# A change to a kernel

A Trainium2 kernel in raw Bass. Each change is traced through the code before it is run; then its result is given, and at the end why.

## The inputs

The reference program's inputs, by name, type and shape:

~~~text
x: float32 [16, 256, 256]
ctx_1024: float32 [16, 256, 256]
L0_attn_Wqkv: float32 [256, 768]
L0_attn_Wproj: float32 [256, 256]
L0_attn_lambda_q1: float32 [128]
L0_attn_lambda_k1: float32 [128]
L0_attn_lambda_q2: float32 [128]
L0_attn_lambda_k2: float32 [128]
L0_xattn_w_q: float32 [256, 256]
L0_xattn_w_k: float32 [256, 256]
L0_xattn_w_v: float32 [256, 256]
L0_xattn_w_o: float32 [256, 256]
L0_xattn_b_o: float32 [256]
L0_ffn_sg_w: float32 [512, 256]
L0_ffn_su_w: float32 [512, 256]
L0_ffn_sd_w: float32 [256, 512]
L0_ffn_router_w: float32 [8, 256]
L0_ffn_routing_bias: float32 [8]
L0_ffn_wg: float32 [8, 512, 256]
L0_ffn_wu: float32 [8, 512, 256]
L0_ffn_wd: float32 [8, 256, 512]
L1_attn_in_proj_w: float32 [1288, 256]
L1_attn_conv_w: float32 [768, 1, 4]
L1_attn_conv_b: float32 [768]
L1_attn_norm_w: float32 [512]
L1_attn_out_proj_w: float32 [256, 512]
L1_attn_dt_bias: float32 [8]
L1_attn_A_log: float32 [8]
L1_attn_D_param: float32 [8]
L1_xattn_Wq: float32 [256, 256]
L1_xattn_bq: float32 [256]
L1_xattn_Wk: float32 [256, 256]
L1_xattn_bk: float32 [256]
L1_xattn_Wv: float32 [256, 256]
L1_xattn_bv: float32 [256]
L1_xattn_Wo: float32 [256, 256]
L1_xattn_bo: float32 [256]
L1_ffn_wi_w: float32 [1024, 256]
L1_ffn_wo_w: float32 [256, 1024]
L1_ffn_lora_As: float32 [8, 16, 256]
L1_ffn_lora_Bs: float32 [8, 1024, 16]
L1_ffn_top_k_indices: int32 [2]
L1_ffn_top_k_values: float32 [2]
~~~

## The kernel

This version passes the check below. Parts that the changes do not touch are left out, as marked.

~~~python
import math
from contextlib import ExitStack
import numpy as np
import concourse.bass as bass
import concourse.mybir as mybir
from concourse.alu_op_type import AluOpType as ALU
ACT = mybir.ActivationFunctionType
AX = mybir.AxisListType
F32 = mybir.dt.float32
F32R = mybir.dt.float32r
BF16 = mybir.dt.bfloat16
I32 = mybir.dt.int32
U32 = mybir.dt.uint32
P = 128
B = 16
# ... lines 16 to 23 left out
class Step:
    def __init__(self, j, c, count=B):
        self.j, self.c, self.count = j, c, count
    def at(self, d=0):
        return self.j * 2 + (self.c + d)
    def nth(self, d=0):
        return self.j + (self.c + d) // 2
    def parity(self, d=0):
        return (self.c + d) % 2
    def has(self, d):
        return not isinstance(self.j, int) or 0 <= self.at(d) < self.count
    def done(self, d=0):
        if isinstance(self.j, int):
# ... lines 37 to 56 left out
    def sb(self, name, shape, dt=F32):
        return self.stack.enter_context(self.nc.sbuf_tensor(f"{self.stage}_{name}", shape, dt))
# ... lines 59 to 81 left out
class RowNorm:
    def __init__(self, m, x_in, x_out, y_done):
# ... lines 84 to 89 left out
        self.gate, self.var_eps, self.rstd = m.sb("gate", [P, 1]), m.sb("var_eps", [P, QT]), m.sb("rstd", [P, QT])
# ... lines 91 to 107 left out
    def residual(self, dve, st, d, banks, row_scale=None):
# ... lines 109 to 113 left out
        for q in range(QT):
            if row_scale is None:
                last = dve.tensor_tensor(self.r[:, q, :], banks[q], self.x_res[p][:, q, :], ALU.add)
            else:
                last = dve.scalar_tensor_tensor(self.r[:, q, :], banks[q], row_scale[:, q:q + 1],
                                                self.x_res[p][:, q, :], ALU.mult, ALU.add)
# ... lines 120 to 124 left out
        dve.memset(self.gate[:], 0.0)
# ... lines 126 to 128 left out
        dve.tensor_scalar(self.var_eps[:], self.mv[:, :, 1], EPS, None, ALU.add).then_inc(self.eps_ready, 1)
# ... lines 130 to 144 left out
def cross_attention(nc, stage, x_in, x_out, ctx_t, weights, biases, bias_cols, consts, causal):
# ... lines 146 to 151 left out
    with ExitStack() as stack:
# ... lines 153 to 187 left out
        gate = m.sb("gate", [P, 1])
# ... lines 189 to 443 left out
        def _(act):
# ... lines 445 to 467 left out
            def load_row(st, d, tile):
                p = st.parity(d)
                act.wait_ge(maxT_kept, st.at(d) * 2 + tile + 1)
                for ab in range(2):
                    at = ab * HALF + TERMS
                    row = q_stack[p][at:at + 1, tile * 4:(tile + 1) * 4, :].bitcast(F32)
                    act.dma_start(row.rearrange("o c (q t) -> o (c q) t", q=QT),
# ... lines 475 to 540 left out
        def _(dve):
# ... lines 542 to 572 left out
            def norm_rows(st):
# ... lines 574 to 578 left out
                dve.tensor_tensor(r[:].rearrange("p q d -> p (q d)"), misc[:],
                                  x_res[p][:].rearrange("p q d -> p (q d)"), ALU.add).then_inc(r_ready, 1)
# ... lines 581 to 584 left out
                dve.memset(gate[:], 0.0)
# ... lines 586 to 588 left out
                dve.tensor_scalar(var_eps[:], mv[:, :, 1], EPS, None, ALU.add).then_inc(eps_ready, 1)
# ... lines 590 to 612 left out
        def _(pool):
# ... lines 614 to 619 left out
            zero = pool.to_reg(0.0) if causal else None
# ... lines 621 to 629 left out
            def mask_probs(st, i):
# ... lines 631 to 633 left out
                pool.affine_select(diagonal, diagonal, [[0, 2], [0, 2], [1, P]], ALU.is_ge, zero, base=0,
# ... lines 635 to 645 left out
            def pad_v(st):
# ... lines 647 to 650 left out
                for par in range(2):
                    for k in range(QT):
                        src, bias = (z.rearrange("p (h a e) -> p h a e", a=2, e=HD)[:, :, par, :]
                                     for z in (v_full[:, k, :], bvo[:, 0, :]))
                        last = pool.tensor_tensor(v_pad[p][:, k, :, par, par, :], src, bias, ALU.add)
# ... lines 656 to 660 left out
            def body(st):
                for i in range(PAIRS):
# ... lines 663 to 675 left out
                    if i == 5 and st.has(-1):
                        p = st.parity(-1)
                        pool.wait_ge(res_loaded[p], (st.nth(-1) + 1) * 16)
                        for q in range(QT):
                            last = pool.tensor_tensor(x_res[p][:, q, :], x_res[p][:, q, :], bvo[:, 1, :], ALU.add)
# ... lines 681 to 686 left out
def self_attention(nc, stage, x_in, x_out, weights, w_out, lambdas, coef_parts, lambda_init, consts, aside):
# ... lines 688 to 693 left out
    with ExitStack() as stack:
# ... lines 695 to 740 left out
        gate = m.sb("gate", [P, 1])
# ... lines 742 to 1128 left out
        def _(dve):
# ... lines 1130 to 1133 left out
            dve.tensor_reduce(lam_sum[:], lam_mul[:], AX.X, ALU.add).then_inc(lam_step, 1)
# ... lines 1135 to 1141 left out
            dve.tensor_scalar(lam[:, 1:2], lam[:, 0:1], lambda_init, None, ALU.add).then_inc(lam_step, 1)
            dve.wait_ge(lam_step, 4)
            dve.scalar_tensor_tensor(coef[:], parts[:, 1:2], lam[:, 1:2], parts[:, 0:1],
                                     ALU.mult, ALU.add).then_inc(lam_step, 1)
# ... lines 1146 to 1172 left out
            def norm_rows(st):
# ... lines 1174 to 1178 left out
                dve.tensor_tensor(r[:].rearrange("p q d -> p (q d)"), misc[:],
                                  x_res[p][:].rearrange("p q d -> p (q d)"), ALU.add).then_inc(r_ready, 1)
# ... lines 1181 to 1184 left out
                dve.memset(gate[:], 0.0)
# ... lines 1186 to 1188 left out
                dve.tensor_scalar(var_eps[:], mv[:, :, 1], EPS, None, ALU.add).then_inc(eps_ready, 1)
# ... lines 1190 to 1217 left out
        def _(pool):
# ... lines 1219 to 1223 left out
            zero = pool.to_reg(0.0)
            def mask_probs(st, d, i):
# ... lines 1226 to 1228 left out
                pool.affine_select(diagonal, diagonal, [[0, 2], [0, 2], [1, P]], ALU.is_ge, zero, base=0,
# ... lines 1230 to 1240 left out
            def pad_v(st):
# ... lines 1242 to 1245 left out
                for par in range(2):
                    zeros = v_pad[p][:, :, par, 1 - par, :]
                    pool.tensor_tensor(v_pad[p][:, :, par, par, :], v_nat[:], zeros,
                                       ALU.add).then_inc(v_padded, 1)
# ... lines 1250 to 1265 left out
            def split_q(st, part):
                pool.wait_ge(qhi_ready, 2 * st.done(3) - 1 + part)
                at = slice(2 * part, 2 * part + 2)
                pool.tensor_tensor(q_split[:, 1, :, at, :], q_full[:, :, at, :], q_split[:, 0, :, at, :].bitcast(F32),
                                   ALU.subtract).then_inc(qlo_ready, 1)
            def body(st):
                for i in range(PAIRS):
                    d, pair = now(st, i)
                    if st.has(d):
                        mask_probs(st, d, pair)
                    if i in (0, 4, 8, 12) and st.has(0):
                        part_o(st, 0, i // 4)
                    if i in (6, 8) and st.has(3):
                        split_q(st, i // 2 - 3)
                    if i == 4 and st.has(-1):
                        pool.wait_ge(eps_ready, st.done(-1))
                        pool.tensor_tensor(rstd[:], var_eps[:], neg_half[:], ALU.pow).then_inc(rstd_ready, 1)
                    if i == 10 and st.has(2):
                        pad_v(st)
                    if i in (1, 9) and st.has(1):
                        sort_q(st, 1 + i // 4)
                    if i == 15 and st.has(2):
                        sort_k(st)
                    if i == 11 and st.has(3):
                        pool.wait_ge(khi_ready, st.done(3))
                        pool.tensor_tensor(k_split[:, 1, :], k_full[:], k_split[:, 0, :].bitcast(F32),
                                           ALU.subtract).then_inc(klo_ready, 1)
            run(pool, body)
NE, TOP, FF = 8, 2, 512
TILE = 256
TQ = TILE // P
SHARED = B * S // TILE
ROUTED = B * S * TOP // TILE + NE - 1
ALL_TILES = ROUTED + SHARED
DEPTH = B * S // TILE
def mixture_of_experts(nc, stage, x_tiles, x_out, prefilled, swdge, router, router_bias, experts_in, experts_out,
                       tables, consts):
    NT = B * QT
    slot0 = SHARED * TILE
    y_tiles = nc.dram_tensor(f"{stage}_y_tiles", (ALL_TILES * TILE, D), F32, kind="Internal").ap()
    with ExitStack() as outer:
        keep = Memory(nc, outer, stage + "k")
        slot = [keep.sb(f"slot{k}", [P, NT], U32) for k in range(TOP)]
        weight = [keep.sb(f"weight{k}", [P, NT]) for k in range(TOP)]
        x_in = x_tiles[0:slot0, :]
        expert_tiles(nc, stage + "e", x_in, x_tiles, y_tiles, slot, weight, router, router_bias, experts_in,
                     experts_out, tables, consts, prefilled, swdge[0:2], swdge[2:4], swdge[4])
        combine(nc, stage + "c", x_in, x_out, y_tiles, slot, weight, swdge[5:8])
def expert_tiles(nc, stage, x_in, x_tiles, y_tiles, slot, weight, router, router_bias, experts_in, experts_out,
                 tables, consts, prefilled, in_loaded, out_loaded, scattered):
    NT = B * QT
    WT = FF // P
    PAIRS = WT // 2
    WIN, WOUT = 2 * KT * FF, WT * D
    GROUP = 4
    SCANS = B
    with ExitStack() as stack:
        m = Memory(nc, stack, stage)
        x_tok = m.sb("x_tok", [P, NT, D])
        ident = m.sb("ident", [P, P])
        rw = m.sb("rw", [P, KT, NE])
        bias = m.sb("bias", [P, NE])
        table = m.sb("table", [P, 4 * P])
        before, ones = table[:, 0:P], table[:, P:2 * P]
        falling = table[:, 2 * P:2 * P + NE]
        steps = table[:, 2 * P + NE:2 * P + NE + DEPTH]
        tile_no = table[:, 2 * P + NE + DEPTH:2 * P + NE + DEPTH + ROUTED]
        part_no = table[:, 3 * P:3 * P + 1]
        scan = [m.sb(f"scan{i}", [P, KT, S]) for i in range(2)]
        full = lambda name: m.sb(name, [P, NT, NE])
        logit, mag, low, e_mag, e_low, den, prob = (full(n) for n in ("logit", "mag", "low", "e_mag", "e_low",
                                                                       "den", "prob"))
        hit, key, rest, both, mine, place = (full(n) for n in ("hit", "key", "rest", "both", "mine", "place"))
        sel = [full(f"sel{k}") for k in range(TOP)]
        total = [full(f"total{i}") for i in range(2)]
        own = full("own")
        top = [m.sb(f"top{k}", [P, NT]) for k in range(TOP)]
        slot_f = m.sb("slot_f", [P, NT])
        pick, den2, rden = m.sb("pick", [P, NT]), m.sb("den2", [P, NT]), m.sb("rden", [P, NT])
        over = m.sb("over", [P, NE, DEPTH])
        ends = [m.sb(f"ends{i}", [P, NE]) for i in range(2)]
# ... lines 1347 to 1355 stand in the diff
        in_lo = [m.sb(f"in_lo{i}", [P, WIN], F32R) for i in range(2)]
        out_hi = [m.sb(f"out_hi{i}", [P, WOUT], F32R) for i in range(2)]
        out_lo = [m.sb(f"out_lo{i}", [P, WOUT], F32R) for i in range(2)]
        x_t = [m.sb(f"x_t{i}", [P, TQ, D]) for i in range(2)]
        x_hi = [m.sb(f"x_hi{i}", [P, KT, TILE], F32R) for i in range(2)]
        x_lo = [m.sb(f"x_lo{i}", [P, KT, TILE], F32R) for i in range(2)]
        silu = [m.sb(f"silu{i}", [P, 2 * TILE]) for i in range(PAIRS)]
        h = [m.sb(f"h{i}", [P, 2 * TILE]) for i in range(PAIRS)]
        h_hi = [[m.sb(f"h_hi{i}{f}", [P, 2, TILE], F32R) for f in range(PAIRS)] for i in range(2)]
        h_lo = [[m.sb(f"h_lo{i}{f}", [P, 2, TILE], F32R) for f in range(PAIRS)] for i in range(2)]
        y = [m.sb(f"y{i}", [P, TQ, D]) for i in range(2)]
        xT_ps = m.ps("xT_ps")
        g_ps = [m.ps(f"g_ps{i}") for i in range(PAIRS)]
        u_ps = [m.ps(f"u_ps{i}") for i in range(PAIRS)]
        y_ps = [m.ps(f"y_ps{i}") for i in range(2)]
        route_ps = m.ps("route_ps")
        logit_ps, prefix_ps = route_ps[:, 0:NT * NE], route_ps[:, NT * NE:2 * NT * NE]
        total_ps = logit_ps
        loaded, raw_loaded = m.sem("loaded"), m.sem("raw_loaded")
        x_there = m.sems("x_there", B // GROUP)
        scan_done, scan_kept, logit_done = m.sem("scan_done"), m.sem("scan_kept"), m.sem("logit_done")
        logit_ready, mag_ready, exp_ready = m.sem("logit_ready"), m.sem("mag_ready"), m.sem("exp_ready")
        low_ready = m.sem("low_ready")
        both_ready, prefix_done, step_done = m.sem("both_ready"), m.sem("prefix_done"), m.sem("step_done")
        slot_ready, zero_set = m.sem("slot_ready"), m.sem("zero_set")
        gate_set = m.sem("gate_set")
        row_ready, rows_named = m.sem("row_ready"), m.sem("rows_named")
        inhi_ready = m.sem("inhi_ready")
        inlo_ready = m.sem("inlo_ready")
        outhi_ready, outlo_ready = m.sem("outhi_ready"), m.sem("outlo_ready")
        x_loaded, stored = m.sems("x_loaded"), m.sems("stored")
        xT_done, xhi_ready, xlo_ready = m.sem("xT_done"), m.sem("xhi_ready"), m.sem("xlo_ready")
        gu_done, silu_ready, h_ready = m.sem("gu_done"), m.sem("silu_ready"), m.sem("h_ready")
        hhi_ready, hlo_ready, down_done = m.sem("hhi_ready"), m.sem("hlo_ready"), m.sem("down_done")
        y_kept = m.sem("y_kept")
        x_rows = x_tiles.rearrange("(i q p) d -> i p q d", q=TQ, p=P)
        y_rows = y_tiles.rearrange("(i q p) d -> i p q d", q=TQ, p=P)
        run = lambda eng, body: batches(eng, body, -1, ALL_TILES + 1, SHARED + 3, 4, ALL_TILES)
        block = m.block()
        def shared(st, d=0):
            return isinstance(st.j, int) and st.at(d) < SHARED
        def sets(st, d=0):
            n = st.at(d) - SHARED + 2
            return min(max(n, 1), ROUTED + 1) if isinstance(st.j, int) else n
        def turn(st, d=0):
            return st.nth(d) - SHARED // 2 + 1
        def buffer(st, d=0):
            return 0 if shared(st, d) else 1 - st.parity(d)
        def fresh(st, d=0):
            return st.has(d) and not shared(st, d)
        def gate_cols(t, k, f):
            return t[:, k * FF + f * P:k * FF + (f + 1) * P]
        def up_cols(t, k, f):
            return t[:, (KT + k) * FF + f * P:(KT + k) * FF + (f + 1) * P]
        @block.sync
        def _(sp):
            for dst, src in ((ident[:], consts["ident"]), (rw[:], router), (bias[:], router_bias.partition_broadcast(P)),
                             (table[:], tables)):
                sp.dma_start(dst, src).then_inc(loaded, 16)
            xs = x_in.rearrange("(g q p) d -> g p q d", q=GROUP * QT, p=P)
            for g in range(B // GROUP):
                sp.dma_start(x_tok[:, g * GROUP * QT:(g + 1) * GROUP * QT, :], xs[g]).then_inc(x_there[g], 16)
                if g == 0:
                    sp.dma_start(in_raw[0][:], experts_in[0:P, :]).then_inc(raw_loaded, 16)
                    sp.dma_start(out_raw[0][:], experts_out[0:P, :]).then_inc(raw_loaded, 16)
            def body(st):
                if fresh(st, 2):
                    if fresh(st):
                        sp.wait_ge(xT_done, st.done(0))
                    elif st.at(2) == SHARED:
                        sp.wait_ge(scattered, TOP * NT * 16)
                    n = st.parity(2)
                    sp.dma_start(x_t[n][:], x_rows[st.at(2)]).then_inc(x_loaded[n], 16)
                if st.has(-2):
                    p = st.parity(0)
                    sp.wait_ge(y_kept, st.done(-2))
                    sp.dma_start(y_rows[st.at(-2)], y[p][:]).then_inc(stored[p], 16)
            run(sp, body)
            for p in range(2):
                sp.wait_ge(stored[p], (ALL_TILES + 1 - p) // 2 * 16)
        @block.tensor
        def _(pe):
# ... lines 1438 to 1465 left out
            def transpose_x(st):
                p = st.parity(1)
                if shared(st, 1):
                    source = x_tok[:, QT * st.at(1):QT * st.at(1) + QT, :]
                else:
                    pe.wait_ge(x_loaded[p], turn(st, 1) * 16)
# ... lines 1472 to 1479 left out
            def expand(st, f):
                p, w, n = st.parity(0), buffer(st), st.at(0) * PAIRS + f
                if f == 0:
                    pe.wait_ge(xhi_ready, st.done(0))
                    pe.wait_ge(xlo_ready, st.done(0))
                    pe.wait_ge(inlo_ready, sets(st))
# ... lines 1486 to 1496 left out
            def contract(st, f):
                p, w, n = st.parity(-1), buffer(st, -1), st.at(-1) * PAIRS + f
                pe.wait_ge(hhi_ready, n + 1)
                pe.wait_ge(hlo_ready, n + 1)
                if f == 0:
                    pe.wait_ge(outlo_ready, sets(st, -1))
# ... lines 1503 to 1513 left out
            def body(st):
                for f in range(PAIRS):
# ... lines 1516 to 1519 left out
                    if f == 0 and shared(st) and st.at(0) == 1:
# ... lines 1521 to 1525 left out
        def _(act):
            for b in range(SCANS):
# ... lines 1528 to 1532 left out
                if b == 7:
                    act.wait_ge(raw_loaded, 32)
                    nc.scalar.activation(in_hi[0][:], in_raw[0][:], ACT.Identity).then_inc(inhi_ready, 1)
# ... lines 1536 to 1544 left out
            def split_in(st):
                p = buffer(st, 1)
                act.wait_ge(in_loaded[p], 16 * turn(st, 1))
                act.wait_ge(gu_done, 2 * PAIRS * st.done(-1))
                nc.scalar.activation(in_hi[p][:], in_raw[p][:], ACT.Identity).then_inc(inhi_ready, 1)
            def split_out(st):
                p = buffer(st)
                act.wait_ge(out_loaded[p], 16 * turn(st))
                act.wait_ge(down_done, PAIRS * st.done(-2))
                nc.scalar.activation(out_hi[p][:], out_raw[p][:], ACT.Identity).then_inc(outhi_ready, 1)
            def body(st):
                p = st.parity(0)
                for f in range(PAIRS):
                    if f == 0 and fresh(st, 1):
# ... lines 1559 to 1567 left out
                    if f == 1 and fresh(st):
# ... lines 1569 to 1578 left out
                        nc.scalar.activation(h_hi[p][f][:].rearrange("p j s -> p (j s)"), h[f][:],
                                             ACT.Identity).then_inc(hhi_ready, 1)
            run(act, body)
        @block.vector
        def _(dve):
            steps_done = [0]
            def then(instruction):
                instruction.then_inc(step_done, 1)
                steps_done[0] += 1
                dve.wait_ge(step_done, steps_done[0])
            by_token = lambda t: t[:].unsqueeze(2).broadcast_to([P, NT, NE])
            by_expert = lambda ap: ap.unsqueeze(1).broadcast_to([P, NT, NE])
            doubled = lambda n: [1 << i for i in range(n.bit_length() - 1)]
            def score_experts():
                dve.wait_ge(logit_done, SCANS)
                dve.tensor_tensor(logit[:], logit_ps.rearrange("p (c e) -> p c e", e=NE),
                                  by_expert(bias[:]), ALU.add).then_inc(logit_ready, 1)
                dve.wait_ge(logit_ready, 1)
                dve.tensor_scalar(low[:], logit[:], 0.0, None, ALU.min).then_inc(low_ready, 1)
                dve.wait_ge(exp_ready, 2)
                then(dve.tensor_scalar(den[:], e_mag[:], 1.0, None, ALU.add))
                then(dve.reciprocal(mag[:], den[:]))
                then(dve.tensor_tensor(prob[:], e_low[:], mag[:], ALU.mult))
            def choose(k):
                if k:
                    then(dve.scalar_tensor_tensor(rest[:], sel[0][:], -2.0, prob[:], ALU.mult, ALU.add))
                source = (prob, rest)[k]
                then(dve.tensor_reduce(top[k][:], source[:], AX.X, ALU.max))
                then(dve.tensor_tensor(hit[:], source[:], by_token(top[k]), ALU.is_equal))
                then(dve.tensor_tensor(key[:], hit[:], by_expert(falling), ALU.mult))
                then(dve.tensor_reduce(pick[:], key[:], AX.X, ALU.max))
                then(dve.tensor_tensor(sel[k][:], key[:], by_token(pick), ALU.is_equal))
                if k == TOP - 1:
                    dve.tensor_tensor(both[:], sel[0][:], sel[1][:], ALU.add).then_inc(both_ready, 1)
            def weigh():
                then(dve.tensor_tensor(den2[:], top[0][:], top[1][:], ALU.add))
                then(dve.reciprocal(rden[:], den2[:]))
                for k in range(TOP):
                    then(dve.tensor_tensor(weight[k][:], top[k][:], rden[:], ALU.mult))
            def sum_before(src, shift):
                dst = total[0] if src is not total[0] else total[1]
                dve.tensor_copy(dst[:, 0:shift, :], src[:, 0:shift, :]).then_inc(step_done, 1)
                steps_done[0] += 1
                then(dve.tensor_tensor(dst[:, shift:, :], src[:, shift:, :], src[:, 0:NT - shift, :], ALU.add))
                return dst
            def count_chunks():
                dve.wait_ge(prefix_done, 1)
                then(dve.tensor_copy(own[:].rearrange("p c e -> p (c e)"), total_ps))
                src = own
                for shift in doubled(NT):
                    src = sum_before(src, shift)
                return src
            def start_experts(src):
                chosen = src[:, NT - 1, :]
                then(dve.tensor_tensor(over[:], chosen.unsqueeze(2).broadcast_to([P, NE, DEPTH]),
                                       steps.unsqueeze(1).broadcast_to([P, NE, DEPTH]), ALU.is_gt))
                then(dve.tensor_reduce(tiles[:], over[:], AX.X, ALU.add))
                end = tiles
                for shift in doubled(NE):
                    dst = ends[0] if end is not ends[0] else ends[1]
                    dve.tensor_copy(dst[:, 0:shift], end[:, 0:shift]).then_inc(step_done, 1)
                    steps_done[0] += 1
                    then(dve.tensor_tensor(dst[:, shift:], end[:, shift:], end[:, 0:NE - shift], ALU.add))
                    end = dst
                then(dve.tensor_tensor(start[:], end[:], tiles[:], ALU.subtract))
                then(dve.tensor_scalar(start[:], start[:], float(TILE), float(SHARED * TILE), ALU.mult, ALU.add))
                return end
            def place_choices(src):
                then(dve.tensor_tensor(place[:], src[:], own[:], ALU.subtract))
                then(dve.tensor_tensor(place[:], place[:], by_expert(start[:]), ALU.add))
                then(dve.tensor_tensor(place[:], place[:], prefix_ps.rearrange("p (c e) -> p c e", e=NE), ALU.add))
                for k in range(TOP):
                    then(dve.tensor_tensor(mine[:], sel[k][:], place[:], ALU.mult))
                    then(dve.tensor_reduce(slot_f[:], mine[:], AX.X, ALU.add))
                    dve.tensor_copy(slot[k][:], slot_f[:]).then_inc(slot_ready, 1)
                    dve.wait_ge(slot_ready, k + 1)
            def name_tiles(end):
                then(dve.tensor_tensor(past[:], end[:].unsqueeze(1).broadcast_to([P, ROUTED, NE]),
                                       tile_no.unsqueeze(2).broadcast_to([P, ROUTED, NE]), ALU.is_le))
                then(dve.tensor_reduce(count[:], past[:], AX.X, ALU.add))
# ... lines 1659 to 1665 stand in the diff
                dve.tensor_tensor(in_lo[p][:], in_raw[p][:], in_hi[p][:].bitcast(F32),
                                  ALU.subtract).then_inc(inlo_ready, 1)
            def lower_out(p, n):
                dve.wait_ge(outhi_ready, n)
                dve.tensor_tensor(out_lo[p][:], out_raw[p][:], out_hi[p][:].bitcast(F32),
                                  ALU.subtract).then_inc(outlo_ready, 1)
            dve.wait_ge(loaded, 4 * 16)
            lower_in(0, 1)
            lower_out(0, 1)
            found = {}
            def route(t, f):
                if (t, f) == (0, 0):
                    choose(0)
                if (t, f) == (0, 1):
                    choose(1)
                if (t, f) == (1, 0):
                    weigh()
                if (t, f) == (1, 1):
                    found["sums"] = count_chunks()
                if (t, f) == (2, 0):
                    found["end"] = start_experts(found["sums"])
                if (t, f) == (2, 1):
                    place_choices(found["sums"])
                if (t, f) == (3, 0):
                    name_tiles(found["end"])
            def body(st):
                p = st.parity(0)
                if fresh(st, 1):
                    lower_in(buffer(st, 1), sets(st, 1))
                for f in range(PAIRS):
                    if f == 1 and st.has(1):
                        dve.wait_ge(xhi_ready, st.done(1))
                        if st.has(-1):
                            dve.wait_ge(gu_done, 2 * PAIRS * st.done(-1))
                        dve.tensor_tensor(x_lo[1 - p][:].rearrange("p k s -> p (k s)"), xT_ps[:],
                                          x_hi[1 - p][:].bitcast(F32).rearrange("p k s -> p (k s)"),
                                          ALU.subtract).then_inc(xlo_ready, 1)
                        if not st.has(0):
                            score_experts()
                    if st.has(0):
                        n = st.at(0) * PAIRS + f
                        dve.wait_ge(gu_done, 2 * n + 2)
                        dve.wait_ge(silu_ready, n + 1)
                        if st.has(-1):
                            dve.wait_ge(hhi_ready, n - 1)
                            dve.wait_ge(hlo_ready, n - 1)
                        dve.tensor_tensor(h[f][:], u_ps[f][:], silu[f][:], ALU.mult).then_inc(h_ready, 1)
                    if f == 0 and st.has(-2):
                        dve.wait_ge(down_done, PAIRS * st.done(-2))
                        if st.has(-4):
                            dve.wait_ge(stored[p], st.nth(-2) * 16)
                        dve.tensor_copy(y[p][:].rearrange("p q d -> p (q d)"), y_ps[p][:]).then_inc(y_kept, 1)
                    if f == 1 and fresh(st):
                        lower_out(buffer(st), sets(st))
                    if shared(st) and st.has(0):
                        route(st.at(0), f)
            run(dve, body)
        @block.gpsimd
        def _(pool):
            pool.memset(zero[:], 0).then_inc(zero_set, 1)
            pool.wait_ge(zero_set, 1)
            pool.wait_ge(prefilled, B * 16)
            FIRST, POINTS = 3, 6
            def scatter(n):
                k, c = n % TOP, n // TOP
                pool.indirect_dma_start(x_tiles, bass.IndirectOffsetOnAxis(ap=slot[k][:, c:c + 1], axis=0),
                                        x_tok[:, c, :], None).then_inc(scattered, 16)
            def scatter_between(t, f):
                steps = ((gu_done, 2 * (t * PAIRS + f) + 1), (gu_done, 2 * (t * PAIRS + f) + 2),
                         (down_done, (t - 1) * PAIRS + f + 1))
                for i, (done, value) in enumerate(steps):
                    n = (t - FIRST) * POINTS + 3 * f + i
                    if 0 <= n < TOP * NT:
                        if n == 0:
                            pool.wait_ge(slot_ready, TOP)
# ... lines 1741 to 1770 stand in the diff
                if fresh(st, 2) or fresh(st, 1):
                    fetch(st)
                for f in range(PAIRS):
                    if st.has(0):
                        n = st.at(0) * PAIRS + f
                        pool.wait_ge(hhi_ready, n + 1)
                        pool.tensor_tensor(h_lo[p][f][:].rearrange("p j s -> p (j s)"), h[f][:],
                                           h_hi[p][f][:].bitcast(F32).rearrange("p j s -> p (j s)"),
                                           ALU.subtract).then_inc(hlo_ready, 1)
                    if shared(st) and st.has(0):
                        scatter_between(st.at(0), f)
            run(pool, body)
def combine(nc, stage, x_in, x_out, y_tiles, slot, weight, routed_loaded):
    with ExitStack() as stack:
        m = Memory(nc, stack, stage)
        y_shared = [m.sb(f"y_shared{i}", [P, QT, D]) for i in range(2)]
        y_routed = [m.sb(f"y_routed{i}", [P, TOP, QT, D]) for i in range(3)]
        part = m.sb("part", [P, TOP, QT, D])
        sh_loaded = m.sems("sh_loaded")
        part_ready, sum_ready = m.sem("part_ready"), m.sem("sum_ready")
        norm = RowNorm(m, x_in, x_out, sum_ready)
        block = m.block()
        @block.sync
        def _(sp):
            for b in range(-1, B + 1):
                st = Step(0, b)
                if st.has(1):
                    p, r0 = st.parity(1), (b + 1) * S
                    norm.load(sp, st, 1)
                    if st.has(-1):
                        sp.wait_ge(part_ready, 4 * st.done(-1))
                    sp.dma_start(y_shared[p][:], y_tiles[r0:r0 + S, :].rearrange("(q p) d -> p q d", p=P)
                                 ).then_inc(sh_loaded[p], 16)
                if st.has(-1):
                    norm.store(sp, st, -1)
            norm.all_stored(sp)
        @block.gpsimd
        def _(pool):
            norm.constants(pool)
            for b in range(-1, B + 1):
                st = Step(0, b)
                if st.has(1):
                    p = (b + 1) % 3
                    if st.has(-2):
                        pool.wait_ge(sum_ready, st.done(-2))
                    for k in range(TOP):
                        for q in range(QT):
                            c = (b + 1) * QT + q
                            pool.indirect_dma_start(y_routed[p][:, k, q, :], None, y_tiles,
                                                    bass.IndirectOffsetOnAxis(ap=slot[k][:, c:c + 1], axis=0)
                                                    ).then_inc(routed_loaded[p], 16)
                if st.has(-1):
                    norm.inverse_root(pool, st, -1)
        @block.vector
        def _(dve):
            for b in range(B):
                st = Step(0, b)
                p, n = st.parity(0), st.done(0)
                dve.wait_ge(sh_loaded[p], (st.nth(0) + 1) * 16)
                dve.wait_ge(routed_loaded[b % 3], (b // 3 + 1) * TOP * QT * 16)
                for k in range(TOP):
                    if k:
                        dve.wait_ge(part_ready, 4 * (n - 1) + 2)
                    elif b:
                        dve.wait_ge(norm.r_ready, n - 1)
                    for q in range(QT):
                        c = b * QT + q
                        before = y_shared[p][:, q, :] if k == 0 else part[:, 0, q, :]
                        last = dve.scalar_tensor_tensor(part[:, k, q, :], y_routed[b % 3][:, k, q, :],
                                                        weight[k][:, c:c + 1], before, ALU.mult, ALU.add)
                        last.then_inc(part_ready, 1)
                dve.wait_ge(part_ready, 4 * n)
                dve.memset(norm.gate[:], 0.0).then_inc(sum_ready, 1)
                if b:
                    norm.finish(dve, st, -1)
                norm.residual(dve, st, 0, [part[:, 1, q, :] for q in range(QT)])
            norm.finish(dve, Step(0, B), -1)
def state_space(nc, stage, x_in, x_out, w_in, conv_w, conv_b, norm_w, w_out, dt_bias, a_log, d_cols, tri, consts):
    N_IN, NH, HP, FT = 1288, 8, 64, 4
    INNER = FT * P
    DT0 = N_IN - NH
    UNITS = 6
    with ExitStack() as stack:
# ... lines 1854 to 1865 left out
        after, one_r = m.sb("after", [P, P], F32R), m.sb("one_r", [P, P], F32R)
# ... lines 1867 to 2156 left out
        def _(dve):
# ... lines 2158 to 2169 left out
            def taps(st, u):
                n, first = st.at(1), (4, 0, 2)[u]
                dve.wait_ge(tap_ready, 3 * n + u + 1)
                for back in range(1, 4):
                    if back > 1:
                        dve.wait_ge(last_tap, 6 * n + 2 * u + back - 1)
                    for j in range(2):
                        last = dve.scalar_tensor_tensor(
                            conv[u][:, j, back:S], in_ps[u % 2][:, j * S:(j + 1) * S - back],
                            cw[:, first + j, 3 - back:4 - back], conv[u][:, j, back:S], ALU.mult, ALU.add)
# ... lines 2180 to 2191 left out
            def body(st):
# ... lines 2193 to 2211 left out
                for u in range(3):
# ... lines 2213 to 2218 left out
                    if u == 2 and st.has(-1):
                        dve.wait_ge(ssq_done, st.done(-1))
                        dve.tensor_scalar(ms[:], g_ps[:, 0:QT], 1.0 / INNER, EPS, ALU.mult,
                                          ALU.add).then_inc(ms_ready, 1)
                if nxt:
# ... lines 2224 to 2226 left out
                    dve.tensor_tensor(v[:], in_ps[1][:, 0:QT * NH].rearrange("p (q h) -> p q h", h=NH),
                                      bias[:].unsqueeze(1).broadcast_to([P, QT, NH]),
                                      ALU.add).then_inc(v_ready, 1)
# ... lines 2230 to 2232 left out
                if nxt:
                    dve.wait_ge(ln_ready, nn)
                    dve.wait_ge(v_ready, nn)
                    dve.scalar_tensor_tensor(dt[:], v[:], 0.0, ln_v[:], ALU.max, ALU.add).then_inc(dt_ready, 1)
# ... lines 2237 to 2254 left out
                if now:
                    for b in range(2):
                        dve.wait_ge(ssm_done, 2 * st.at(0) + b + 1)
                        for j in range(2):
                            f = 2 * b + j
                            last = dve.scalar_tensor_tensor(yd[:, f, :], xs[p][:, f, :], dcol[:, f:f + 1],
                                                            y_ps[b][:, j * S:(j + 1) * S], ALU.mult, ALU.add)
# ... lines 2262 to 2315 left out
def lora_feed_forward(nc, stage, x_in, x_out, wi, wo, lora_a, lora_b, top_idx, top_val, expert_of_row, rank_of_row,
# ... lines 2317 to 2322 left out
    with ExitStack() as stack:
# ... lines 2324 to 2543 left out
        def _(dve):
# ... lines 2545 to 2554 left out
            def merge(n):
                d, cols = block_of(n)
                dve.wait_ge(lora_done, n + 1)
                dve.tensor_tensor(merged[:, d, cols], z_ps[n][:], w_in[:, d, cols], ALU.add).then_inc(merged_ready, 1)
# ... lines 2559 to 2579 left out
            def body(st):
                for f in range(PAIRS):
# ... lines 2582 to 2594 left out
                    if st.has(0):
# ... lines 2596 to 2603 left out
                        dve.scalar_tensor_tensor(g_full[f % 2][:], z0[f % 2][:], val[:, 0:1], z1[f % 2][:],
                                                 ALU.mult, ALU.add).then_inc(g_ready, 1)
# ... lines 2606 to 2627 left out
def decoder(nc, a, out):
    rows = B * S
    mid = [nc.dram_tensor(f"mid{i}", (rows, D), F32, kind="Internal").ap() for i in range(4)]
    x_tiles = nc.dram_tensor("x_tiles", (ALL_TILES * TILE, D), F32, kind="Internal").ap()
    with ExitStack() as stack:
# ... lines 2633 to 2635 left out
        slots = x_tiles[SHARED * TILE:, :].rearrange("(b r) d -> b (r d)", b=B).rearrange("b (p c) -> b p c", p=P)
# ... lines 2637 to 2641 left out
        mixture_of_experts(nc, "moe", x_tiles, mid[1], slots_filled, swdge, a["router"], a["router_bias"],
                           a["experts_in"], a["experts_out"], a["moe_tables"], a)
# ... lines 2644 to 2648 left out
def layout(inputs):
# ... lines 2650 to 2654 left out
    def expert(*parts):
        return np.concatenate([kmajor(w.T).reshape(P, -1) for w in parts], axis=1)
# ... lines 2657 to 2665 left out
    a["ones"] = np.broadcast_to(np.repeat(np.eye(2), HD, axis=1), (P, 2, 2 * HD)).astype(np.float32)
# ... lines 2667 to 2692 left out
    a["experts_in"] = np.concatenate([expert(g["L0_ffn_sg_w"], g["L0_ffn_su_w"])]
# ... lines 2694 to 2730 left out
~~~

## The check

Each version is built for the chip and then run in the instruction-level simulator with its race detector on. The run must end, and the outputs must be finite and agree with the reference within bounds. A version can fail by a data race, a semaphore race, a deadlock, NaN or inf, wrong values, a read of memory that it has not written, or a refusal by the build. The simulator fills memory that was never written with NaN and refuses most reads of bytes that still belong to an earlier tile.

## Change 1, to the kernel above

~~~diff
--- before.py
+++ after.py
@@ -1347,9 +1347,9 @@
         tiles, start = m.sb("tiles", [P, NE]), m.sb("start", [P, NE])
         past, count = m.sb("past", [P, ROUTED, NE]), m.sb("count", [P, ROUTED])
         tile_expert = m.sb("tile_expert", [P, ALL_TILES])
-        row = [m.sb(f"row{i}", [P, 1], U32) for i in range(2)]
-        tile_row, zero = m.sb("tile_row", [P, ALL_TILES], U32), m.sb("zero", [P, 1], U32)
-        gate = m.sb("gate", [P, 1], U32)
+        row = [m.sb(f"row{i}", [P, 2], U32) for i in range(2)]
+        tile_row, zero = m.sb("tile_row", [P, ALL_TILES + 1], U32), m.sb("zero", [P, 2], U32)
+        gate = m.sb("gate", [P, 2], U32)
         in_raw = [m.sb(f"in_raw{i}", [P, WIN]) for i in range(2)]
         out_raw = [m.sb(f"out_raw{i}", [P, WOUT]) for i in range(2)]
         in_hi = [m.sb(f"in_hi{i}", [P, WIN], F32R) for i in range(2)]
@@ -1659,7 +1659,7 @@
                 then(dve.memset(tile_expert[:], 0.0))
                 then(dve.tensor_scalar(tile_expert[:, SHARED:ALL_TILES], count[:], float(NE - 1), 1.0,
                                        ALU.min, ALU.add))
-                dve.tensor_scalar(tile_row[:], tile_expert[:], float(P), part_no,
+                dve.tensor_scalar(tile_row[:, 0:ALL_TILES], tile_expert[:], float(P), part_no,
                                   ALU.mult, ALU.add).then_inc(rows_named, 1)
             def lower_in(p, n):
                 dve.wait_ge(inhi_ready, n)
@@ -1741,30 +1741,34 @@
                         pool.wait_ge(done, value)
                         scatter(n)
             def fetch(st):
+                p, picks = st.parity(0), st.at(0) - SHARED + 2
+                if not shared(st) or picks > 0:
+                    pool.wait_ge(row_ready, picks)
+                else:
+                    pool.wait_ge(rows_named, 1)
+                if fresh(st):
+                    pool.wait_ge(in_loaded[buffer(st)], 16 * turn(st))
+                if fresh(st, -1):
+                    pool.wait_ge(out_loaded[buffer(st, -1)], 16 * turn(st, -1))
+                pool.tensor_tensor(row[p][:], tile_row[:, bass.ds(st.at(1), 2)], zero[:],
+                                   ALU.add).then_inc(row_ready, 1)
+                pool.wait_ge(row_ready, picks + 1)
+                if not shared(st) or picks > 0:
+                    pool.wait_ge(gate_set, picks)
                 if fresh(st, 2):
-                    n = st.parity(2)
-                    if isinstance(st.j, int) and st.at(2) == SHARED:
-                        pool.wait_ge(rows_named, 1)
-                    if fresh(st):
-                        pool.wait_ge(out_loaded[buffer(st)], 16 * turn(st))
                     pool.wait_ge(inlo_ready, sets(st))
-                    pool.tensor_tensor(row[n][:], tile_row[:, bass.ds(st.at(2), 1)], zero[:],
-                                       ALU.add).then_inc(row_ready, 1)
-                    pool.wait_ge(row_ready, sets(st, 2) - 1)
                 if fresh(st, 1):
                     pool.wait_ge(outlo_ready, sets(st, -1))
-                gates = st.at(0) - SHARED + 2
-                if not shared(st) or gates > 0:
-                    pool.wait_ge(gate_set, gates)
                 pool.tensor_tensor(gate[:], zero[:], zero[:], ALU.add).then_inc(gate_set, 1)
                 if fresh(st, 2):
-                    pool.indirect_dma_start(in_raw[buffer(st, 2)][:], None, experts_in,
-                                            bass.IndirectOffsetOnAxis(ap=row[st.parity(2)][:], axis=0)
-                                            ).then_inc(in_loaded[buffer(st, 2)], 16)
+                    n = buffer(st, 2)
+                    pool.indirect_dma_start(in_raw[n][:], None, experts_in,
+                                            bass.IndirectOffsetOnAxis(ap=row[p][:, 1:2], axis=0)
+                                            ).then_inc(in_loaded[n], 16)
                 if fresh(st, 1):
                     n = buffer(st, 1)
                     pool.indirect_dma_start(out_raw[n][:], None, experts_out,
-                                            bass.IndirectOffsetOnAxis(ap=row[st.parity(1)][:], axis=0)
+                                            bass.IndirectOffsetOnAxis(ap=row[p][:, 0:1], axis=0)
                                             ).then_inc(out_loaded[n], 16)
             def body(st):
                 p = st.parity(0)
~~~

### Trace

1. The diff, hunk by hunk.
- Hunk 1: `row[i]`, `zero` and `gate` grow from `[P, 1]` to `[P, 2]` U32. `tile_row` grows from `[P, ALL_TILES]` to `[P, ALL_TILES + 1]`.
- Hunk 2: the VectorE write in `name_tiles` now targets `tile_row[:, 0:ALL_TILES]`. It still increments `rows_named`.
- Hunk 3, first half: `fetch` copies two columns, `tile_row[:, bass.ds(st.at(1), 2)]`, into `row[st.parity(0)]` on every call. It adds waits on `row_ready`, `rows_named`, `in_loaded[buffer(st)]` and `out_loaded[buffer(st, -1)]`, and drops the wait on `out_loaded[buffer(st)]`.
- Hunk 3, second half: `inlo_ready`, `outlo_ready` and `gate_set` are waited on before the `gate` write. The `in_raw` gather takes offsets from `row[p][:, 1:2]` and the `out_raw` gather from `row[p][:, 0:1]`.

2. Constants. `B` is 16. The source `x_tok[:, QT * st.at(1):QT * st.at(1) + QT, :]` serves as one tile of `TILE` = 256 tokens, and `part_ready` counts 4 = TOP·QT per batch. So QT = 2 and S = 256. That gives SHARED = 16, ROUTED = 16·256·2/256 + 7 = 39 and ALL_TILES = 55. `tile_row` has columns 0..55. Write t = `st.at(0)`. `fetch` runs when `fresh(st, 2) or fresh(st, 1)`. `fresh(st, 2)` holds for t+2 in 16..54, so t = 14..52. `fresh(st, 1)` holds for t = 15..53. `fetch` therefore runs for t = 14..53, 40 calls. `batches` and the body of `Step.done` are left out. `has` returns true for a non-integer `j`, so the last trips must be static steps for `has` to cut them off.

3. Shapes and operands. Is any widened operand illegal? `row[p][:]`, the two-column slice and `zero[:]` are all `[P, 2]` U32 in SBUF on GpSimd, with no PSUM operand. The Trainium skill, "GPSIMD Engine Reference", states that a tensor_tensor add with all three operands of one 32-bit integer dtype is an exact integer add. `row[p][:, 1:2]` starts 4 bytes in, a multiple of the element size. `pool.memset(zero[:], 0)` covers both columns. SBUF grows by a few bytes per partition. In hunk 2 the output `[P, 55]` matches `tile_expert[:]`.

4. `row_ready`. `picks` = t − 14, and each call increments once.
- t = 14: picks 0 and `shared` is true, so the else branch waits `rows_named >= 1`, posted by `name_tiles` at route (3, 0). The copy makes the value 1, and `wait_ge(row_ready, picks + 1)` asks for 1.
- t = 15: the first wait asks 1, the copy makes 2, the second wait asks 2.
- t = 30: asks 16, then 17.
- t = 53: asks 39, then 40.

At most one increment is outstanding at each wait, so each value has a single source. The wait for `picks + 1` stands before both gathers, which orders their offset reads after the copy.

5. `gate_set`. The wait `gate_set >= picks` asks the same values as the old `gates`: none at t = 14, 1 at t = 15, 39 at t = 53. The `gate` write increments once per call, so the write-after-write on `gate` stays ordered.

6. Can `row[p]` be overwritten while a gather still reads it? At call t, `row[p]` was last used at call t−2. There it fed the `in_raw` gather for tile t (`in_loaded[buffer(st)]`) and the `out_raw` gather for tile t−1 (`out_loaded[buffer(st, -1)]`). `turn` for tile n is n//2 − 7.
- t = 14 and 15: first use of `row[0]` and `row[1]`, and neither wait fires.
- t = 16: `row[0]` fed only tile 16's in-gather, buffer 1 − 0 = 1. The wait is `in_loaded[1] >= 16`. Tile 15 is shared, so there is no out wait.
- t = 17: `row[1]` fed tile 17's in-gather (buffer 0, turn 1) and tile 16's out-gather (buffer 1, turn 1). The waits are `in_loaded[0] >= 16` and `out_loaded[1] >= 16`.
- t = 53: `in_loaded[0] >= 16·19` for tile 53, the 19th odd tile from 17. `out_loaded[1] >= 16·19` for tile 52, the 19th even tile from 16.

Any next DMA on each of those semaphores is issued later in the same call, so only one DMA per semaphore is in flight at the wait. The two new waits close this hazard. The removed wait on `out_loaded[buffer(st)]` guarded the old reuse of `row[n]` by tile t's out-gather. Its job passes to the `buffer(st, -1)` wait one call later.

7. Destination buffers. From t = 15 on, the in-gather for tile t+2 overwrites the `in_raw` buffer of tile t. `inlo_ready >= sets(st)` still precedes it: at t = 16 it asks 2, posted by `lower_in` for tile 16 after `inhi_ready`. The out-gather for tile t+1 is preceded by `outlo_ready >= sets(st, -1)`. Both waits only moved below the row copy. Every new wait depends on DMAs issued two calls earlier or on this engine's own increments, so no cycle appears.

8. Offset values. `ds(st.at(1), 2)` reads columns t+1 and t+2. Column 0 of `row[p]` names tile t+1 and goes to the out-gather for `buffer(st, 1)`. Column 1 names tile t+2 and goes to the in-gather for `buffer(st, 2)`. The experts fetched are unchanged. At t = 14 column 15 is read, and it is written, since `tile_expert` is cleared over all 55 columns before `tile_row` is formed.

9. Who writes column 55 of `tile_row`? At t = 52 the read covers columns 53 and 54. At t = 53, `fresh(st, 1)` is true for tile 54, so `fetch` runs. The copy is no longer inside `if fresh(st, 2):`, so it reads `ds(54, 2)`, columns 54 and 55. The extra column keeps this inside the tensor. The only writer of `tile_row` is `dve.tensor_scalar(tile_row[:, 0:ALL_TILES], ...)`, columns 0..54. The printed VectorE and GpSimd blocks of this stage, including the lines in the diff, hold no memset of it. Column 55 is read without ever being written in this stage. The attention stages ran earlier and allocate SBUF through their own `ExitStack`, so those bytes are either never written or left by an earlier tensor. The value lands in `row[1][:, 1]`, which no gather uses, as `fresh(st, 2)` is false at t = 53. It reaches no output, and as U32 data it is not a NaN in any float path.

10. Weighing. Steps 3 to 8 close on the quoted lines, with no race, deadlock or wrong offset. The one fault is the read of `tile_row[:, 55]` at t = 53, which happens on every schedule. The check counts a read of unwritten memory as a failure, and the simulator refuses most reads of bytes that still belong to an earlier tile. The remaining doubt is that a NaN fill read as integers and then discarded could go unnoticed. The forecast is a failure at the last `fetch`, by a read of unwritten or stale memory.

Verdict before the run: it reads memory that it has not written, or goes out of bounds (chance of passing: 17 in 100).

### Result

The version read memory that it had not written, or went out of bounds.

~~~text
RuntimeError: Attempt to read data for sbuf tensor moee_tile_row (id: 164) accessed memory that's potentially conflicting with
  - cross_stacks0 (line 58, 
~~~

## Trying a fix

Step 9 found this: `moee_tile_row` in the message is `tile_row`, whose column 55 `name_tiles` never writes. The conflicting bytes belong to `cross_stacks0`; the message is cut after its line 58. The repair must write column 55 before `rows_named`; a wider `tile_expert`, already cleared whole, supplies it.

~~~diff
--- before.py
+++ after.py
@@ -1347,5 +1347,5 @@
         tiles, start = m.sb("tiles", [P, NE]), m.sb("start", [P, NE])
         past, count = m.sb("past", [P, ROUTED, NE]), m.sb("count", [P, ROUTED])
-        tile_expert = m.sb("tile_expert", [P, ALL_TILES])
+        tile_expert = m.sb("tile_expert", [P, ALL_TILES + 1])
         row = [m.sb(f"row{i}", [P, 2], U32) for i in range(2)]
         tile_row, zero = m.sb("tile_row", [P, ALL_TILES + 1], U32), m.sb("zero", [P, 2], U32)
@@ -1660,5 +1660,5 @@
                 then(dve.tensor_scalar(tile_expert[:, SHARED:ALL_TILES], count[:], float(NE - 1), 1.0,
                                        ALU.min, ALU.add))
-                dve.tensor_scalar(tile_row[:, 0:ALL_TILES], tile_expert[:], float(P), part_no,
+                dve.tensor_scalar(tile_row[:], tile_expert[:], float(P), part_no,
                                   ALU.mult, ALU.add).then_inc(rows_named, 1)
             def lower_in(p, n):
~~~

The memset clears all 56 columns of `tile_expert`, and the final `tensor_scalar` then writes all 56 of `tile_row` before `rows_named` rises, so the two-column read at t = 53 finds written bytes. No semaphore count changes. Space grows by 4 bytes per partition. Column 55 holds `part_no` and feeds no gather. What remains is a fault in the moved waits that the early stop hid; steps 4 to 7 hold, so that is unlikely. Chance of passing: 90 in 100.

The patched version passed the check.

The run confirms that column 55 was the fault and that the moved waits hide no second one in the simulator; the patched version was not run on a chip. The patch cures the unwritten read and gives up nothing of the change. The forecast says "steps 4 to 7 hold", but step 7's "Both waits only moved below the row copy" is false: `outlo_ready` already stood below it. The try's "must write column 55" is too strict: by the code, a last copy that leaves column 55 unread at t = 53 would also remove the fault.

## Why change 1 failed

The rule that decides comes from the check: most reads of bytes that still belong to an earlier tensor, this one among them, are refused until the bytes are written under the new name, even when the value is then discarded. In the passing kernel the copy stood inside `if fresh(st, 2):` and read one column, 54 at most, so every column of `tile_row` that was read had been written.

By the code only the checker objects: the stale word lands in `row[1][:, 1]`, which only the `in_raw` gather uses, and `fresh(st, 2)` is false for tile 55.

The trace in hindsight. The forecast was right, and step 9 decided it. Two side remarks are false, and neither touches the failure. Step 1 lists `rows_named` among the added waits, but the old `fetch` already waited for it at `st.at(2) == SHARED`, so that wait was only moved. Step 7 says both waits moved below the row copy, but only `inlo_ready` did. The recount gives SHARED 16, ROUTED 39, ALL_TILES 55, 40 calls and turn 19 for tiles 52 and 53. Step 2 rested on the left-out `batches` for static last trips. Step 9 left open whether the bytes were never written or left by an earlier tensor; the message settles it for the latter. Step 10's doubt is settled for stale bytes: the read is refused although the value is discarded. The case of never-used bytes was not run. The trace named no second fault, and the patched version showed none.

To carry over. When a sliding read is widened or moved out of its guard and the table gets a padding column to keep it in bounds, run the last trip by hand. If it reads that column, check that some instruction writes it under the table's own name first, even if the value is then discarded.
